# A change to a kernel

A Trainium2 kernel in raw Bass. Each change is traced through the code before it is run; then its result is given, and at the end why.

## The inputs

From the reference program:

~~~python
kernel_name = 'mk_cond_seq_d4_seqx_r8_0c1cfa'
~~~

The reference program's inputs, by name, type and shape:

~~~text
x: float32 [2, 512, 128]
cond_1024: float32 [2, 128]
fside_1x1xSxS_0: float32 [1, 1, 512, 512]
L0_cond_norm_g: float32 [128]
L0_cond_norm_b: float32 [128]
L0_cond_Wq: float32 [128, 128]
L0_cond_bq: float32 [128]
L0_cond_Wk: float32 [128, 128]
L0_cond_bk: float32 [128]
L0_cond_Wv: float32 [128, 128]
L0_cond_bv: float32 [128]
L0_cond_emb_W: float32 [128, 256]
L0_cond_emb_b: float32 [256]
L0_cond_sn_g: float32 [128]
L0_cond_sn_b: float32 [128]
L0_cond_out_W: float32 [128, 128]
L0_cond_out_b: float32 [128]
L1_cond_ada_w: float32 [128, 768]
L1_cond_ada_b: float32 [768]
L1_cond_ssm_w1: float32 [128, 128]
L1_cond_ssm_b1: float32 [128]
L1_cond_ssm_w2: float32 [128, 128]
L1_cond_ssm_b2: float32 [128]
L1_cond_ff_w1: float32 [128, 256]
L1_cond_ff_b1: float32 [256]
L1_cond_ff_w2: float32 [256, 128]
L1_cond_ff_b2: float32 [128]
L2_cond_norm1_g: float32 [128]
L2_cond_norm1_b: float32 [128]
L2_cond_Wq: float32 [128, 128]
L2_cond_Wk: float32 [128, 128]
L2_cond_Wv: float32 [128, 128]
L2_cond_Wo: float32 [128, 128]
L2_cond_norm2_g: float32 [128]
L2_cond_norm2_b: float32 [128]
L2_cond_W1: float32 [128, 512]
L2_cond_W2: float32 [512, 128]
L2_cond_ada_W: float32 [128, 768]
L2_cond_ada_b: float32 [768]
L3_cond_qkv_w: float32 [384, 128]
L3_cond_q_bias: float32 [128]
L3_cond_v_bias: float32 [128]
L3_cond_scale_mul: float32 [1, 16, 1, 1]
L3_cond_proj_w: float32 [128, 128]
L3_cond_proj_b: float32 [128]
L3_cond_fc1_w: float32 [512, 128]
L3_cond_fc1_b: float32 [512]
L3_cond_fc2_w: float32 [128, 512]
L3_cond_fc2_b: float32 [128]
L3_cond_ada_w: float32 [768, 128]
L3_cond_ada_b: float32 [768]
~~~

## The kernel

This version passes the check below. Parts that the changes do not touch are left out, as marked.

~~~python
from contextlib import ExitStack
import numpy as np
import concourse.bass as bass
from concourse import mybir
ALU = mybir.AluOpType
ACT = mybir.ActivationFunctionType
AX = mybir.AxisListType
F32 = mybir.dt.float32
F32R = mybir.dt.float32r
P = 128
B, T, H, DH = 2, 512, 16, 8
TT = T // P
HG = 4
NG = B * H // HG
NE = NG * HG * TT
GB = H // HG
SP = 32
# ... lines 18 to 23 stand in the diff
LAG = 24
LN_EPS = [1e-5, 1e-5, 1e-6, 1e-6, 1e-5, 1e-5, 1e-6, 1e-6]
NLN = len(LN_EPS)
LN_STATE = [0, None, 1, 2, 3, 4, 5, 6]
NMOD = 20
NUP = 7
NO_BIAS = (3, 4)
W_LOADS = [
    [("ones", 128), ("cond", 2), ("scales", 16), ("vec", 100), ("mod0", 256), ("ident", 128), ("blocks", 128), ("l0_q", 128),
     ("l0_k", 128), ("l0_v", 128), ("l0_bq", 128), ("l0_bv", 128), ("l0_o", 128)],
# ... lines 34 to 40 left out
for _name, _n in [("modb", NMOD), ("g", 2 * NLN), ("b", 2 * NLN), ("outb", 2 * NUP), ("eps", NLN), ("bk", 1),
                  ("l1_a", 1), ("l1_c", 2), ("l2_a", 0), ("l3_a", 4), ("l3_bq", 1), ("scale", 1)]:
# ... lines 43 to 45 left out
MLPS = [
    (2, 1, "l1_a", "l1_b", "l1_a", ACT.Gelu, 1),
    (3, 2, "l1_c", "l1_d", "l1_c", ACT.Gelu_apprx_tanh, 2),
# ... lines 49 to 55 stand in the diff
            return ctx.enter_context(nc.sbuf_tensor(name, shape, dt))
        def sem(name):
            return ctx.enter_context(nc.semaphore(name))
        wt, load_of = {}, {}
        tiles = []
        for n, cols in enumerate(W_LOADS):
            tile = sb(f"weights{n}", [P, sum(c for _, c in cols)])
# ... lines 63 to 69 left out
        ones, ident, blocks, sumsel = wt["ones"], wt["ident"], wt["blocks"], wt["sumsel"]
        state = [sb(f"state{k}", [P, B, T]) for k in range(2)]
        state_b = sb("state_b", [P, B, T])
        xc = sb("xc", [P, B, T])
        sq = sb("sq", [P, B, T])
        lnv = sb("lnv", [P, B, T])
        rstd = sb("rstd", [P, B, T])
        xn = sb("xn", [P, B, T])
        xm = sb("xm", [P, B, T])
        hid = sb("hid", [P, 4, B, T])
        silc = sb("silc", [P, 2])
# ... lines 81 to 87 left out
        qs = sb("qs", [P, B, T])
        qd = hid[:, 0]
        qe = hid[:, 1]
        qp = hid[:, 2]
        qmx = sb("qmx", [P, B, TT * H])
        qsum = sb("qsum", [P, B, TT * H])
        kmx = sb("kmx", [P, B, 4])
# ... lines 95 to 100 left out
        qh = [hid[:, t].bitcast(F32R) for t in range(2)]
        ql = [hid[:, 2 + t].bitcast(F32R) for t in range(2)]
        vx = sb("vx", [P, NG, TT, HG, SP])
        qg = [sb(f"qg{u}", [P, T], F32R) for u in range(RING)]
        kg = [sb(f"kg{u}", [P, HG, T], F32R) for u in range(RING)]
        diag = sb("diag", [P, T])
        mx = [sb(f"mx{u}", [P, TT * HG]) for u in range(2)]
        nmx = [sb(f"nmx{u}", [P, TT, 2, HG], F32R) for u in range(2)]
        mrow = [sb(f"mrow{u}", [HG * 2, T], F32R) for u in range(2)]
        prob = [sb(f"prob{n}", [P, 2, T]) for n in range(NPROB // 2)]
        osb = [sb(f"osb{u}", [P, T]) for u in range(2)]
        inv = [sb(f"inv{u}", [P, TT * HG]) for u in range(2)]
        onorm = hid[:, :, :, :].rearrange("p a b t -> p (a b) t")
        junk = [sb(f"junk{n}", [P, T]) for n in range(2)]
        ctxm = junk[0][:, 0:B * P].rearrange("p (b n) -> p b n", b=B)
# ... lines 116 to 130 stand in the diff
        ld_bq, ld_bk = sem("ld_bias_q"), sem("ld_bias_k")
        s_silc, s_modmm, s_mod, s_modok = sem("silu_cond"), sem("mod_products"), sem("mod_steps"), sem("mods_ready")
# ... lines 133 to 136 left out
        s_q0, s_k0, s_v0 = sem("l0_q"), sem("l0_k"), sem("l0_v")
        s_qstep, s_qd, s_qe, s_qp = sem("l0_q_steps"), sem("l0_q_shifted"), sem("l0_q_exp"), sem("l0_q_probs")
        s_kstep, s_kb, s_ke = sem("l0_k_steps"), sem("l0_k_shift"), sem("l0_k_exp")
# ... lines 140 to 142 left out
        s_rows = sem("rows_written")
        s_ones, s_qmul = sem("ones_rows"), sem("scale_clipped")
        att = []
        for a in range(3):
            att.append({n: sem(f"{n}{a}") for n in (
# ... lines 148 to 150 left out
            if a == 1:
                att[a]["b_score"] = sem("b_score1")
# ... lines 153 to 159 stand in the diff
                             "bias_shift_spread", "bias_k_shifted"))
        s_out = sem("out_written")
        def w(name, a=0, n=P):
            return wt[name][:, a:a + n]
# ... lines 164 to 169 left out
        def v1(name, k=0):
            return vec[:, VEC[name] + k:VEC[name] + k + 1]
# ... lines 172 to 176 left out
        def loaded(eng, name):
            eng.wait_ge(ld_w[load_of[name]], 16)
# ... lines 179 to 194 left out
        def _(sp):
            sp.dma_start(state[0][:, 0, :], xT[:, 0, :]).then_inc(ld_x[0], 16)
            sp.dma_start(tiles[0][:], loads[0]).then_inc(ld_w[0], 16)
            sp.dma_start(state[0][:, 1, :], xT[:, 1, :]).then_inc(ld_x[1], 16)
            for n in range(1, len(W_LOADS)):
                sp.dma_start(tiles[n][:], loads[n]).then_inc(ld_w[n], 16)
            sp.dma_start(bk_all[:], bias_k).then_inc(ld_bk, 16)
# ... lines 202 to 229 stand in the diff
                        for t in range(2):
# ... lines 231 to 236 stand in the diff
                    for i in range(NG):
                        if i + 2 < NG:
# ... lines 239 to 249 stand in the diff
            for b in range(B):
                x_ready(sp, NUP, b)
                sp.dma_start(out[:, b, :], state[NUP % 2][:, b, :]).then_inc(s_out, 16)
            sp.wait_ge(s_out, 16 * B)
        @block.tensor
        def _(pe):
            mm = nc.tensor.matmul
            def norm(n):
                for b in range(B):
                    if LN_STATE[n] is None:
                        pe.wait_ge(s_ysb, b + 1)
                        src = ysb
                    else:
                        x_ready(pe, LN_STATE[n], b)
                        src = state[LN_STATE[n] % 2]
                    mm(ps[:, b, :], ones, src[:, b, :], start=True, stop=True).then_inc(s_mean, 1)
                for b in range(B):
                    pe.wait_ge(s_sq, nth(n, b))
                    mm(ps[:, 2 + b, :], ones, sq[:, b, :], start=True, stop=True).then_inc(s_var, 1)
            def mlp(m):
                n, nb, w1, w2, _, _, _ = MLPS[m]
                base = mlp_base[m]
                for b in range(B):
# ... lines 273 to 282 stand in the diff
                for b in range(B):
                    for j in range(nb):
                        pe.wait_ge(s_hid, base + b * nb + j + 1)
                        last = mm(ps[:, b, :], w(w2, j * P), hid[:, j, b, :], start=(j == 0), stop=(j == nb - 1))
                    last.then_inc(s_m2, 1)
            def attention(a):
                s = att[a]
                def softmax(v):
                    s = att[v]
                    ring = 2 * BANKS if v == BOUNDED else BANKS
# ... lines 293 to 299 stand in the diff
                           start=True, stop=True).then_inc(s["a_score"], 1)
                    def turn_max(i):
# ... lines 302 to 306 left out
                        for qt in range(TT):
                            last = nc.tensor.transpose(ps[0:2 * HG, 7, qt * P:(qt + 1) * P],
                                                       nmx[i % 2][:, qt, :, :].rearrange("p t j -> p (t j)").bitcast(F32),
                                                       ident)
                        last.then_inc(s["m_turned"], 1)
                    def score(e):
# ... lines 313 to 319 stand in the diff
                            pe.wait_ge(s["b_exp"], e - ring + 1)
                        mm(ps[:, e % ring, :], kg[i % RING][:, j, kt * P:(kt + 1) * P], qg[i % RING][:],
                           start=True, stop=True).then_inc(s["b_raw"], 1)
                    def values(n):
                        i, kt = n // TT, n % TT
                        if v == BOUNDED:
                            pe.wait_ge(s["dv_biased"], 3 * (n + 1))
                            pe.wait_ge(s["gp_biased"], n + 1)
                        else:
                            pe.wait_ge(s["b_exp"], 4 * n + 4)
                        if kt == 0:
                            pe.wait_ge(att[a]["v_ready"], TT * (1 + i // GB))
                            if v == BOUNDED and i >= 2:
                                pe.wait_ge(s["o_norm"], i - 1)
                            if v != BOUNDED and i >= 1:
                                pe.wait_ge(s["o_copied"], i)
                        for j in range(HG):
                            last = mm(ps[SP * j:SP * (j + 1), out_bank(v, i), :], vx[:, i, kt, j, :], prob_of(4 * n + j),
                                      start=(kt == 0), stop=(kt == TT - 1))
                        last.then_inc(s["pv"], 1)
                    def turn_sums(i):
# ... lines 341 to 345 left out
                        for qt in range(TT):
                            last = mm(ps[:, turn_bank(v, i), qt * HG:(qt + 1) * HG], osb[i % 2][:, qt * P:(qt + 1) * P], sumsel,
                                      start=True, stop=True)
                        last.then_inc(s["o_sum"], 1)
                    def spread(i):
                        pe.wait_ge(s["o_inv"], i + 1)
                        if v != BOUNDED:
                            pe.wait_ge(s["m_row"], min(i + 3, NG))
                        for qt in range(TT):
                            for j in range(HG):
                                wide = inv[i % 2][:, qt * HG + j:qt * HG + j + 1].to_broadcast([P, SP])
                                last = mm(ps[SP * j:SP * (j + 1), turn_bank(v, i), qt * P:(qt + 1) * P], wide, ident, start=True, stop=True)
                        last.then_inc(s["o_spread"], 1)
                    if v != BOUNDED:
                        for n in range(LAG):
                            if n == 20:
                                turn_max(0)
                            a_block(n)
                    back = 13 if v == BOUNDED else ring + 3
                    for e in range(NE + back - 2):
                        i = e // 16
                        if e < NE:
                            score(e)
                        if v != BOUNDED and e + LAG < NE:
                            a_block(e + LAG)
                        if e >= back and (e - back) % 4 == 0:
# ... lines 372 to 377 stand in the diff
                            spread(i - 1)
                        if v == BOUNDED and e % 16 == 3 and 2 <= i:
# ... lines 380 to 382 left out
                    turn_sums(NG - 1)
                    spread(NG - 1)
                    for b in range(B):
                        for g in range(GB):
                            pe.wait_ge(s["o_norm"], b * GB + g + 1)
                            last = mm(ps[:, b, :], w(("l2_o", "l3_o")[a], g * P), onorm[:, b * GB + g, :],
                                      start=(g == 0), stop=(g == GB - 1))
                        last.then_inc(att[a]["proj"], 1)
                if a == 0:
                    for b in range(B):
# ... lines 393 to 399 left out
                        for t in range(TT):
                            last = mm(ps[:, b, t * P:(t + 1) * P], xm[:, b, t * P:(t + 1) * P], w("l2_v"),
                                      start=True, stop=True)
                        last.then_inc(s["v_mm"], 1)
                else:
                    for b in range(B):
                        pe.wait_ge(s_ln, nth(6, b))
                        for n, name in enumerate(("l3_q", "l3_k")):
                            mm(ps[:, 4 + 2 * b + n, :], w(name), xm[:, b, :], start=True, stop=True).then_inc(s["qkv"], 1)
                        for t in range(TT):
                            last = mm(ps[:, b, t * P:(t + 1) * P], xm[:, b, t * P:(t + 1) * P], w("l3_v"),
                                      start=True, stop=True)
# ... lines 412 to 418 stand in the diff
                    by_bound(pe, softmax)
# ... lines 420 to 431 stand in the diff
                    last = mm(ps[:, 4 + b, t * P:(t + 1) * P], xm[:, b, t * P:(t + 1) * P], w("l0_q"), start=True, stop=True)
                last.then_inc(s_q0, 1)
                for t in range(TT):
# ... lines 435 to 440 stand in the diff
                for t in range(TT):
                    last = nc.tensor.transpose(ps[:, 6 + b, t * P:(t + 1) * P], ke[:, b, t * P:(t + 1) * P], ident)
                last.then_inc(s_ktT, 1)
            for b in range(B):
                pe.wait_ge(s_ktok, b + 1)
                pe.wait_ge(s_vtok, b + 1)
                for t in range(TT):
                    last = mm(ps[:, b, 0:P], ktok[:, b, t * P:(t + 1) * P], vtok[:, b, t * P:(t + 1) * P],
                              start=(t == 0), stop=(t == TT - 1))
                last.then_inc(s_ctx, 1)
            for b in range(B):
                pe.wait_ge(s_qp, b + 1)
                for t in range(TT):
                    last = nc.tensor.transpose(ps[:, 4 + b, t * P:(t + 1) * P], qp[:, b, t * P:(t + 1) * P], ident)
                last.then_inc(s_qTp, 1)
            for b in range(B):
                pe.wait_ge(s_qT, b + 1)
                pe.wait_ge(s_ctxm, b + 1)
                mm(ps[:, 2 + b, :], ctxm[:, b, :], qT[:, b, :], start=True, stop=True).then_inc(s_y, 1)
            norm(1)
            for b in range(B):
                pe.wait_ge(s_silh, b + 1)
# ... lines 463 to 472 stand in the diff
            attention(0)
            norm(5)
            mlp(2)
            norm(6)
            loaded(pe, "l3_q")
            attention(1)
            norm(7)
            mlp(3)
# ... lines 481 to 487 stand in the diff
                    if LN_STATE[n] is None:
                        dv.wait_ge(s_ysb, b + 1)
# ... lines 490 to 497 stand in the diff
                    V.tensor_tensor(xn[:, b, :], xc[:, b, :], rstd[:, b, :], ALU.mult).then_inc(s_xnn, 1)
                    dv.wait_ge(s_xnn, nth(n, b))
                    V.tensor_scalar(xm[:, b, :], xn[:, b, :], ln_a[:, n, b:b + 1], ln_b[:, n, b:b + 1],
                                    ALU.mult, ALU.add).then_inc(s_ln, 1)
            def update(k, ready, base):
                for b in range(B):
                    dv.wait_ge(ready, base + b + 1)
                    if k in NO_BIAS:
                        x_ready(dv, k, b)
                        src = state[k % 2]
                    else:
                        dv.wait_ge(s_xb, [0, 1, 2, None, None, 3, 4][k] * 2 + b + 1)
                        src = state_b
                    V.scalar_tensor_tensor(out=state[(k + 1) % 2][:, b, :], in0=ps[:, b, :], scalar=gate[:, k, b:b + 1],
                                           in1=src[:, b, :], op0=ALU.mult, op1=ALU.add).then_inc(s_x, 1)
            def split_pair(s, b, t, src, ready, count):
                dv.wait_ge(ready, count)
                dv.wait_ge(s["hi"], 2 * b + t + 1)
                V.tensor_tensor(ql[t][:, b, :], src, qh[t][:, b, :].bitcast(F32), ALU.subtract).then_inc(s["lo"], 1)
            def attention(a):
                s = att[a]
                if a == 0:
                    for b in range(B):
                        for n, (name, dst) in enumerate((("qcos", xc), ("qsin", sq), ("cos", lnv), ("sin", rstd))):
# ... lines 522 to 542 stand in the diff
                        for t in range(TT):
                            V.tensor_tensor(vx[:, b * GB:(b + 1) * GB, t, :, 0:DH],
# ... lines 545 to 562 stand in the diff
                        i, c = n // 16, n % 16
                        dv.wait_ge(s["a_score"], n + 1)
                        dst = mx[i % 2][:, c:c + 1]
                        bank = ps[:, BANKS + n % BANKS, :]
                        if v == 0:
                            V.tensor_reduce(dst, bank, AX.X, ALU.max).then_inc(s["a_max"], 1)
# ... lines 569 to 596 left out
                    if v != BOUNDED:
# ... lines 598 to 605 left out
                        for e in range(NE - LAG, NE):
                            if v == 1:
                                add_bias(e)
# ... lines 609 to 617 stand in the diff
                    else:
                        for n in range(NE // HG):
# ... lines 620 to 624 left out
                            V.tensor_tensor(pair[:], pair[:], bk_sb[kt].unsqueeze(1).to_broadcast([P, 2, T]),
                                            ALU.mult).then_inc(s["dv_biased"], 2)
                            dv.wait_ge(s["b_exp"], 4 * n + 4)
                            V.tensor_tensor(prob_of(4 * n + 2), prob_of(4 * n + 2), bk_sb[kt],
                                            ALU.mult).then_inc(s["dv_biased"], 1)
# ... lines 630 to 633 left out
                        normalise(NG - 2)
                        invert(NG - 1)
                        normalise(NG - 1)
                if a == 0:
# ... lines 638 to 671 stand in the diff
            V.tensor_scalar(smax[:, 1:2], smax[:, 0:1], float(np.log(BOUND)), None, ALU.is_gt).then_inc(s_flag0, 1)
            dv.wait_ge(ld_w[0], 16)
            V.tensor_copy(ln_a[:, 0, :], vec[:, VEC["g"]:VEC["g"] + 2]).then_inc(s_modok, 1)
            V.tensor_copy(ln_b[:, 0, :], vec[:, VEC["b"]:VEC["b"] + 2]).then_inc(s_modok, 1)
# ... lines 676 to 681 stand in the diff
                            ALU.add).then_inc(s_mod, 1)
            dv.wait_ge(s_mod, 1)
            V.tensor_scalar(scale1[:], mods[:, 0:7, :], 1.0, None, ALU.add).then_inc(s_mod, 1)
            V.tensor_copy(gate[:, 1:NUP, :], mods[:, 14:20, :]).then_inc(s_mod, 1)
            dv.wait_ge(s_mod, 3)
            V.tensor_tensor(ln_a[:, 1:NLN, :], scale1[:],
                            vec[:, VEC["g"] + 2:VEC["g"] + 2 * NLN].rearrange("p (n b) -> p n b", b=B),
                            ALU.mult).then_inc(s_modok, 1)
            V.tensor_tensor(ln_t[:], scale1[:], vec[:, VEC["b"] + 2:VEC["b"] + 2 * NLN].rearrange("p (n b) -> p n b", b=B),
                            ALU.mult).then_inc(s_mod, 1)
            dv.wait_ge(s_modok, 3)
            V.tensor_tensor(gate_b[:], gate[:], vec[:, VEC["outb"]:VEC["outb"] + 2 * NUP].rearrange("p (n b) -> p n b", b=B),
                            ALU.mult).then_inc(s_modok, 1)
# ... lines 695 to 718 stand in the diff
                                ps[:, b, :].rearrange("p (t n) -> p t n", t=TT),
                                wt["l0_bv"].unsqueeze(1).to_broadcast([P, TT, P]), ALU.add).then_inc(s_vtok, 1)
            for b in range(B):
                dv.wait_ge(s_qe, b + 1)
                V.tensor_reduce(qsum[:, b, :], qe[:, b, :].rearrange(h8, d=DH), AX.X, ALU.add).then_inc(s_qstep, 1)
                dv.wait_ge(s_qstep, 2 * b + 5)
                V.reciprocal(qsum[:, b, :], qsum[:, b, :]).then_inc(s_qstep, 1)
                dv.wait_ge(s_qstep, 2 * b + 6)
                V.tensor_tensor(qp[:, b, :].rearrange(h8, d=DH), qe[:, b, :].rearrange(h8, d=DH),
                                qsum[:, b, :].unsqueeze(2).to_broadcast([P, TT * H, DH]), ALU.mult).then_inc(s_qp, 1)
            for b in range(B):
                dv.wait_ge(s_ke, b + 1)
                V.reciprocal(kmx[:, b, 0:1], kmx[:, b, 3:4]).then_inc(s_kstep, 1)
                dv.wait_ge(s_kstep, b + 5)
                dv.wait_ge(s_ctx, b + 1)
                V.scalar_tensor_tensor(out=ctxm[:, b, :], in0=ps[:, b, 0:P], scalar=kmx[:, b, 0:1], in1=blocks,
                                       op0=ALU.mult, op1=ALU.mult).then_inc(s_ctxm, 1)
            for b in range(B):
                dv.wait_ge(s_qTp, b + 1)
                V.tensor_copy(qT[:, b, :], ps[:, 4 + b, :]).then_inc(s_qT, 1)
# ... lines 739 to 747 stand in the diff
            update(3, att[0]["proj"], 0)
            norm(5)
            update(4, s_m2, 4)
            norm(6)
            attention(1)
            update(5, att[1]["proj"], 0)
            norm(7)
            update(6, s_m2, 6)
        @block.scalar
        def _(act):
            A = nc.scalar.activation
            def log_exp_table():
                nc.scalar.preload_act_table_set("natural_log_exp_and_others")
            def norm(n):
                log_exp_table()
                for b in range(B):
                    act.wait_ge(s_xc, nth(n, b))
                    A(sq[:, b, :], xc[:, b, :], ACT.Square).then_inc(s_sq, 1)
                for b in range(B):
                    act.wait_ge(s_var, nth(n, b))
                    A(lnv[:, b, :], ps[:, 2 + b, :], ACT.Ln, bias=v1("eps", n)).then_inc(s_lnv, 1)
                    act.wait_ge(s_lnv, nth(n, b))
                    A(rstd[:, b, :], lnv[:, b, :], ACT.Exp, scale=-0.5).then_inc(s_rstd, 1)
            def mlp(m):
                _, nb, _, _, bias, func, _ = MLPS[m]
                base = mlp_base[m]
                for b in range(B):
                    for j in range(nb):
                        act.wait_ge(s_m1, base + b * nb + j + 1)
                        A(hid[:, j, b, :], ps[:, 4 + (b * nb + j) % 4, :], func,
                          bias=v1(bias, j) if bias else 0.0).then_inc(s_hid, 1)
            def attention(a):
                s = att[a]
                if a == 0:
                    for n in range(4):
# ... lines 783 to 815 stand in the diff
                    def m_row(i):
# ... lines 817 to 819 left out
                        A(mrow[i % 2][:], ps[0:2 * HG, 7, :], ACT.Copy).then_inc(s["m_row"], 1)
# ... lines 821 to 885 left out
            norm(5)
            mlp(2)
            norm(6)
            act.wait_ge(s_qmul, 1)
            attention(1)
            norm(7)
            mlp(3)
        @block.gpsimd
        def _(gp):
# ... lines 895 to 902 stand in the diff
            G.tensor_scalar(qmul[:, 0:1], v1("scale"), float(np.log(100.0)), None, ALU.min).then_inc(s_qmul, 1)
            def biased(k):
                for b in range(B):
                    x_ready(gp, k, b)
                    G.tensor_scalar(state_b[:, b, :], state[k % 2][:, b, :], gate_b[:, k, b:b + 1], None,
                                    ALU.add).then_inc(s_xb, 1)
            def attention(a):
                s = att[a]
# ... lines 911 to 929 left out
def kernel(**inputs):
# ... lines 931 to 956 left out
    mod = np.stack([E[l][:, j] for l, j in order], 1)
# ... lines 958 to 960 left out
        return np.stack([c for c in cols for _ in range(B)], 1)
# ... lines 962 to 983 left out
    qkv = d["L3_cond_qkv_w"].T
    parts = {
# ... lines 986 to 993 left out
        "l3_q": qkv[:, :P], "l3_k": qkv[:, P:2 * P], "l3_v": qkv[:, 2 * P:], "l3_bv": wide(d["L3_cond_v_bias"]),
        "l3_o": strips(d["L3_cond_proj_w"].T), "l3_a": d["L3_cond_fc1_w"].T, "l3_b": blocked(d["L3_cond_fc2_w"].T),
    }
    arrays = {"xT": np.ascontiguousarray(d["x"].transpose(2, 0, 1))}
    for n, cols in enumerate(W_LOADS):
        arrays[f"weights{n}_in"] = np.ascontiguousarray(np.concatenate([parts[name] for name, _ in cols], 1))
# ... lines 1000 to 1009 stand in the diff
~~~

## The check

Each version is built for the chip and then run in the instruction-level simulator with its race detector on. The run must end, and the outputs must be finite and agree with the reference within bounds. A version can fail by a data race, a semaphore race, a deadlock, NaN or inf, wrong values, a read of memory that it has not written, or a refusal by the build. The simulator fills memory that was never written with NaN and refuses most reads of bytes that still belong to an earlier tile.

## Change 1, to the kernel above

~~~diff
--- before.py
+++ after.py
@@ -18,6 +18,7 @@
 SPLIT = 3 * DH
 SHIFT = SPLIT + 2
 RING = 3
+LN_SCALE, ROOT_LN_SCALE = 2.0 ** 16, 2.0 ** 8
 NPROB = 16
 BOUND, BIAS_RANGE = 60.0, 80.0
 BANKS = 3
@@ -49,7 +50,7 @@
     (5, 4, "l2_a", "l2_b", None, ACT.Gelu, 4),
     (7, 4, "l3_a", "l3_b", "l3_a", ACT.Gelu_apprx_tanh, 6),
 ]
-def build(nc, xT, loads, bias_q, bias_k, const_rows, out):
+def build(nc, xT, loads, bias_q, bias_k, rows_q, rows_k, out):
     ctx = ExitStack()
     with ctx:
         def sb(name, shape, dt=F32):
@@ -116,15 +117,16 @@
         bq_sb = wt["mod"][:, 0:TT * T].rearrange("p (q n) -> p q n", q=TT)
         bk_all = sb("bias_k", [P, TT, T])
         bk_sb = [bk_all[:, t, :] for t in range(TT)]
-        qmul = sb("qmul", [P, 2])
+        qmul = sb("qmul", [P, 3])
         flag = sb("flag", [1, 1], mybir.dt.int32)
         smax = sb("smax", [1, 3])
         bmax = sb("bmax", [P, TT])
         bmin = sb("bmin", [P, TT])
         brange = sb("brange", [P, TT])
-        over = sb("over", [P, 2])
+        over = sb("over", [P, 1])
         over_all = sb("over_all", [P, 1])
-        scratch = {(a, t): nc.dram_tensor(f"split_{t}{a}", [NG, HG, SHIFT, T], F32).ap() for a in range(2) for t in "qk"}
+        scratch = {(a, t): nc.dram_tensor(f"split_{t}{a}", [NG, HG, SP if t == "q" else SHIFT, T], F32).ap()
+                   for a in range(2) for t in "qk"}
         ps = ctx.enter_context(nc.psum_tensor("ps", [P, 8, T], F32))
         ld_x = [sem(f"ld_x{b}") for b in range(B)]
         ld_w = [sem(f"ld_w{n}") for n in range(len(W_LOADS))]
@@ -153,7 +155,7 @@
             if a < 2:
                 att[a] |= {n: sem(f"{n}{a}") for n in (
                     "qkv", "rot", "qsum", "hi", "lo", "split_w0", "split_w1", "v_mm", "v_ready", "proj", "t1", "t2", "qf",
-                    "nrm")}
+                    "nrm", "q_scale", "ln")}
         BOUNDED = 2
         s_flag0, s_over, s_flag, s_bmax, s_bshift, s_bdiag, s_bspread, s_bks = (
             sem(n) for n in ("flag_steps", "over_bounds_summed", "flag", "bias_max", "bias_shifted", "bias_diag",
@@ -202,28 +204,30 @@
             sp.wait_ge(s_modmm, 1)
             sp.dma_start(bq_sb, bias_q).then_inc(ld_bq, 16)
             for a in range(2):
-                for t, value in enumerate("qk"):
-                    sp.dma_start(scratch[a, value][:, :, SPLIT:SHIFT, :].rearrange("i j r n -> (i j) r n"),
-                                 const_rows[t]).then_inc(s_rows, 16)
+                for t, rows in (("q", rows_q), ("k", rows_k)):
+                    sp.dma_start(scratch[a, t][:, :, SPLIT:, :].rearrange("i j r n -> (i j) r n"), rows).then_inc(s_rows, 16)
             for a in range(2):
                 s = att[a]
-                for b in range(B):
+                def send(b):
                     for t in range(2):
-                        sp.wait_ge(s["lo"], 2 * b + t + 1)
+                        sp.wait_ge(att[a]["lo"], 2 * b + t + 1)
                         rows = [(qh, 0), (qh, 1), (ql, 2)] if t == 0 else [(qh, 0), (ql, 1), (qh, 2)]
                         for half, r in rows:
                             dst = scratch[a, "qk"[t]][b * GB:(b + 1) * GB, :, r * DH:(r + 1) * DH, :]
                             sp.dma_start(dst.rearrange("g j d n -> (g j) d n"),
-                                         half[t][:, b, :].bitcast(F32)).then_inc(s[f"split_w{b}"], 16)
+                                         half[t][:, b, :].bitcast(F32)).then_inc(att[a][f"split_w{b}"], 16)
                 def groups(v):
                     s = att[v]
                     def stage(i):
                         if i >= RING:
                             sp.wait_ge(s["b_raw"], 16 * (i - RING + 1))
+                        if i % GB == 0:
+                            sp.wait_ge(att[a][f"split_w{i // GB}"], 16 * 6)
+                        done = s[f"stage{i % RING}"]
+                        sp.dma_start(qg[i % RING][:].bitcast(F32),
+                                     scratch[a, "q"][i].rearrange("j r n -> (j r) n")).then_inc(done, 16)
                         for j in range(HG):
                             rows = slice(SP * j, SP * j + SHIFT)
-                            done = s[f"stage{i % RING}"]
-                            sp.dma_start(qg[i % RING][rows, :].bitcast(F32), scratch[a, "q"][i, j]).then_inc(done, 16)
                             sp.dma_start(kg[i % RING][rows, j, :].bitcast(F32), scratch[a, "k"][i, j]).then_inc(done, 16)
                     def stage_m(i):
                         sp.wait_ge(s["m_row"], i + 1)
@@ -231,6 +235,7 @@
                             sp.dma_start(qg[i % RING][SPLIT + t::SP, :].bitcast(F32),
                                          mrow[i % 2][t * HG:(t + 1) * HG, :].bitcast(F32)).then_inc(s[f"mrow_in{i % 2}"], 16)
                     stage(0)
+                    send(1)
                     stage(1)
                     if v != BOUNDED:
                         stage_m(0)
@@ -239,11 +244,10 @@
                             stage(i + 2)
                         if v != BOUNDED and i + 1 < NG:
                             stage_m(i + 1)
-                sp.wait_ge(s["split_w0"], 16 * 6)
-                sp.wait_ge(s["split_w1"], 16 * 6)
+                send(0)
                 sp.wait_ge(s_rows, 64)
                 if a == 0:
-                    sp.wait_ge(s_ones, 6)
+                    sp.wait_ge(s_ones, RING)
                     groups(0)
                 else:
                     by_bound(sp, groups)
@@ -273,10 +277,6 @@
                     pe.wait_ge(s_ln, nth(n, b))
                     for j in range(nb):
                         c = b * nb + j
-                        if m == 1 and c == 2:
-                            pe.wait_ge(s_flag, 1)
-                        if m == 1 and c == 3:
-                            pe.wait_ge(s_bks, TT)
                         if c >= 4:
                             pe.wait_ge(s_hid, base + c - 3)
                         mm(ps[:, 4 + c % 4, :], w(w1, j * P), xm[:, b, :], start=True, stop=True).then_inc(s_m1, 1)
@@ -293,7 +293,7 @@
                     def a_block(n):
                         i, qt, j = n // 16, n % 16 // 4, n % 4
                         if n % 16 == 0:
-                            pe.wait_ge(s[f"stage{i % RING}"], 2 * HG * 16 * (i // RING + 1))
+                            pe.wait_ge(s[f"stage{i % RING}"], (1 + HG) * 16 * (i // RING + 1))
                         if n >= BANKS:
                             pe.wait_ge(s["a_max"], n - BANKS + 1)
                         mm(ps[:, BANKS + n % BANKS, :], qg[i % RING][:, qt * P:(qt + 1) * P], kg[i % RING][:, j, :],
@@ -313,7 +313,7 @@
                         i, kt, j = e // 16, e % 16 // 4, e % 4
                         if e % 16 == 0:
                             if v == BOUNDED:
-                                pe.wait_ge(s[f"stage{i % RING}"], 2 * HG * 16 * (i // RING + 1))
+                                pe.wait_ge(s[f"stage{i % RING}"], (1 + HG) * 16 * (i // RING + 1))
                             else:
                                 pe.wait_ge(s[f"mrow_in{i % 2}"], 32 * (i // 2 + 1))
                         if e >= ring:
@@ -372,6 +372,11 @@
                             values((e - back) // 4)
                         if v != BOUNDED and e % 16 == 11 and i + 1 < NG:
                             turn_max(i + 1)
+                        if v == 0 and e == NE - 8:
+                            pe.wait_ge(s_bdiag, TT)
+                            mm(ps[:, BANKS, :], ones, diag[:], start=True, stop=True).then_inc(s_bspread, 1)
+                            pe.wait_ge(s_flag0, 3)
+                            mm(ps[:, BANKS + 1, 0:1], ones, over_all[:], start=True, stop=True).then_inc(s_over, 1)
                         if v != BOUNDED and e % 16 == 6 and 1 <= i < NG:
                             turn_sums(i - 1)
                         if v != BOUNDED and e % 16 == 14 and 1 <= i < NG:
@@ -412,7 +417,9 @@
                         last.then_inc(s["v_mm"], 1)
                     for n in range(4):
                         pe.wait_ge(s["t1"], n + 1)
-                        mm(ps[:, 4 + n, :], blocks, (xc, sq)[n % 2][:, n // 2, :], start=True, stop=True).then_inc(s["qsum"], 1)
+                        if n >= 2:
+                            pe.wait_ge(s["t2"], n - 1)
+                        mm(ps[:, 2 + n % 2, :], blocks, (xc, sq)[n % 2][:, n // 2, :], start=True, stop=True).then_inc(s["qsum"], 1)
                 if a == 0:
                     softmax(0)
                 else:
@@ -420,12 +427,6 @@
             loaded(pe, "ones")
             pe.wait_ge(s_silc, 1)
             norm(0)
-            for j in range(NMOD):
-                if j == 2:
-                    loaded(pe, "mod")
-                wj = w("mod0", j * P) if j < 2 else w("mod", (j - 2) * P)
-                last = mm(ps[:, 7, 2 * j:2 * j + 2], wj, silc[:], start=True, stop=True)
-            last.then_inc(s_modmm, 1)
             for b in range(B):
                 pe.wait_ge(s_ln, nth(0, b))
                 for t in range(TT):
@@ -435,6 +436,12 @@
                     last = mm(ps[:, b, t * P:(t + 1) * P], xm[:, b, t * P:(t + 1) * P], w("l0_v"), start=True, stop=True)
                 last.then_inc(s_v0, 1)
                 mm(ps[:, 2 + b, :], w("l0_k"), xm[:, b, :], start=True, stop=True).then_inc(s_k0, 1)
+            for j in range(NMOD):
+                if j == 2:
+                    loaded(pe, "mod")
+                wj = w("mod0", j * P) if j < 2 else w("mod", (j - 2) * P)
+                last = mm(ps[:, 7, 2 * j:2 * j + 2], wj, silc[:], start=True, stop=True)
+            last.then_inc(s_modmm, 1)
             pe.wait_ge(s_mod, 1)
             for b in range(B):
                 pe.wait_ge(s_ke, b + 1)
@@ -463,10 +470,6 @@
                 mm(ps[:, b, :], w("l0_o"), silh[:, b, :], start=True, stop=True).then_inc(s_o0, 1)
             norm(2)
             mlp(0)
-            pe.wait_ge(s_bdiag, TT)
-            mm(ps[:, 7, :], ones, diag[:], start=True, stop=True).then_inc(s_bspread, 1)
-            pe.wait_ge(s_flag0, 3)
-            mm(ps[:, 6, 0:1], ones, over_all[:], start=True, stop=True).then_inc(s_over, 1)
             norm(3)
             mlp(1)
             norm(4)
@@ -481,7 +484,7 @@
         @block.vector
         def _(dv):
             V = nc.vector
-            def norm(n, meanwhile=None):
+            def norm(n):
                 for b in range(B):
                     dv.wait_ge(s_mean, nth(n, b))
                     src = ysb if LN_STATE[n] is None else state[LN_STATE[n] % 2]
@@ -490,8 +493,6 @@
                     else:
                         x_ready(dv, LN_STATE[n], b)
                     V.tensor_tensor(xc[:, b, :], src[:, b, :], ps[:, b, :], ALU.subtract).then_inc(s_xc, 1)
-                if meanwhile:
-                    meanwhile()
                 for b in range(B):
                     dv.wait_ge(s_rstd, nth(n, b))
                     dv.wait_ge(s_xc, nth(n, b))
@@ -522,21 +523,14 @@
                             dv.wait_ge(s["qkv"], 4 * b + n + 1)
                             V.tensor_tensor(dst[:, b, :], ps[:, 4 + n, :], wt[name], ALU.mult).then_inc(s["rot"], 1)
                         for t in range(2):
-                            src = (xn, junk[b])[t]
                             dst = xn[:, b, :] if t == 0 else junk[b][:]
                             dv.wait_ge(s["rot"], 4 * b + 2 * t + 2)
                             x1, x2 = ((xc, sq), (lnv, rstd))[t]
                             V.tensor_tensor(dst, x1[:, b, :], x2[:, b, :], ALU.add).then_inc(s["qf"], 1)
-                            split_pair(s, b, t, dst, s["qf"], 2 * b + t + 1)
-                        dv.wait_ge(s["v_mm"], b + 1)
-                        if b == 0:
-                            dv.wait_ge(s_ones, 8)
-                        for t in range(TT):
-                            V.tensor_copy(vx[:, b * GB:(b + 1) * GB, t, :, 0:DH],
-                                          ps[:, b, t * P:(t + 1) * P].rearrange("p (g j d) -> p g j d", g=GB, j=HG)
-                                          ).then_inc(s["v_ready"], 1)
+                        for t in range(2):
+                            split_pair(s, b, t, xn[:, b, :] if t == 0 else junk[b][:], s["qf"], 2 * b + t + 1)
                 else:
-                    for b in range(B):
+                    def values(b):
                         dv.wait_ge(s["v_mm"], b + 1)
                         if b == 0:
                             dv.wait_ge(att[0]["pv"], NE // HG)
@@ -545,18 +539,27 @@
                                             ps[:, b, t * P:(t + 1) * P].rearrange("p (g j d) -> p g j d", g=GB, j=HG),
                                             wt["l3_bv"].rearrange("p (g j d) -> p g j d", g=GB, j=HG),
                                             ALU.add).then_inc(s["v_ready"], 1)
-                    for n in range(4):
-                        b, t = n // 2, n % 2
-                        dv.wait_ge(s["qsum"], n + 1)
-                        V.tensor_scalar((lnv, rstd)[t][:, b, :], ps[:, 4 + n, :], 1e-24, None, ALU.max).then_inc(s["t2"], 1)
-                    for n in range(4):
-                        b, t = n // 2, n % 2
-                        dv.wait_ge(s["nrm"], n + 1)
-                        src = (xn, qs)[t][:, b, :]
-                        dv.wait_ge(s["rot"], n + 1)
-                        V.scalar_tensor_tensor(out=src, in0=src, scalar=(qmul[:, 1:2], 1.0)[t], in1=(lnv, rstd)[t][:, b, :],
-                                               op0=ALU.mult, op1=ALU.mult).then_inc(s["qf"], 1)
-                        split_pair(s, b, t, src, s["qf"], n + 1)
+                    for b in range(B):
+                        for t in range(2):
+                            dv.wait_ge(s["qsum"], 2 * b + t + 1)
+                            V.tensor_scalar((lnv, rstd)[t][:, b, :], ps[:, 2 + t, :], 1e-24, None,
+                                            ALU.max).then_inc(s["t2"], 1)
+                        if b == 0:
+                            dv.wait_ge(s["q_scale"], 1)
+                            V.tensor_scalar(qmul[:, 2:3], qmul[:, 1:2], ROOT_LN_SCALE, None, ALU.mult).then_inc(s["q_scale"], 1)
+                            dv.wait_ge(s["q_scale"], 2)
+                        for t in range(2):
+                            n = 2 * b + t
+                            dv.wait_ge(s["nrm"], n + 1)
+                            if t == 0:
+                                dv.wait_ge(s["rot"], b + 1)
+                            src = xn[:, b, :] if t == 0 else ps[:, 5 + 2 * b, :]
+                            V.scalar_tensor_tensor(out=(xn, qs)[t][:, b, :], in0=src,
+                                                   scalar=(qmul[:, 2:3], ROOT_LN_SCALE)[t], in1=(lnv, rstd)[t][:, b, :],
+                                                   op0=ALU.mult, op1=ALU.mult).then_inc(s["qf"], 1)
+                        for t in range(2):
+                            split_pair(s, b, t, (xn, qs)[t][:, b, :], s["qf"], 2 * b + t + 1)
+                        values(b)
                 def softmax(v):
                     s = att[v]
                     def maximum(n):
@@ -609,9 +612,14 @@
                             if e == NE - 22:
                                 invert(NG - 3)
                             if e == NE - 12:
+                                if v == 0:
+                                    bias_maxima()
+                                    bias_range()
                                 normalise(NG - 3)
                             if e == NE - 6:
                                 invert(NG - 2)
+                        if v == 0:
+                            bias_shift()
                         normalise(NG - 2)
                         invert(NG - 1)
                         normalise(NG - 1)
@@ -638,34 +646,33 @@
                     softmax(0)
                 else:
                     by_bound(dv, softmax)
-            def bias_shift():
+            def bias_maxima():
                 dv.wait_ge(ld_bq, 16)
                 V.tensor_reduce(bmax[:], bq_sb, AX.X, ALU.max).then_inc(s_bmax, 1)
                 dv.wait_ge(s_bmax, 1)
                 for t in range(TT):
                     V.tensor_scalar(diag[:, t * P:(t + 1) * P], ident, bmax[:, t:t + 1], float(P),
                                     ALU.mult, ALU.mult).then_inc(s_bdiag, 1)
+            def bias_range():
                 V.tensor_reduce(bmin[:], bq_sb, AX.X, ALU.min).then_inc(s_bmax, 1)
+                dv.wait_ge(s_bmax, 2)
+                V.tensor_tensor(brange[:], bmax[:], bmin[:], ALU.subtract).then_inc(s_bmax, 1)
+                dv.wait_ge(s_bmax, 3)
+                V.tensor_reduce(over[:], brange[:], AX.X, ALU.max).then_inc(s_bmax, 1)
+                dv.wait_ge(s_bmax, 4)
+                V.tensor_scalar(over_all[:], over[:], BIAS_RANGE, None, ALU.is_gt).then_inc(s_flag0, 1)
+            def bias_shift():
                 for t in range(TT):
-                    dv.wait_ge(s_bmax, 2)
                     V.tensor_scalar(bq_sb[:, t, :], bq_sb[:, t, :], bmax[:, t:t + 1], None,
                                     ALU.subtract).then_inc(s_bshift, 1)
-                V.tensor_tensor(brange[:], bmax[:], bmin[:], ALU.subtract).then_inc(s_bmax, 1)
-                dv.wait_ge(s_bmax, 3)
-                V.tensor_reduce(over[:, 0:1], brange[:], AX.X, ALU.max).then_inc(s_bmax, 1)
-                dv.wait_ge(s_bmax, 4)
-                V.tensor_scalar(over_all[:], over[:, 0:1], BIAS_RANGE, None, ALU.is_gt).then_inc(s_flag0, 1)
-            def choose_path():
-                dv.wait_ge(s_over, 1)
-                V.tensor_tensor(smax[:, 2:3], ps[0:1, 6, 0:1], smax[:, 1:2], ALU.add).then_inc(s_flag0, 1)
-                dv.wait_ge(s_flag0, 4)
-                V.tensor_scalar(flag[:], smax[:, 2:3], 0.0, None, ALU.is_gt).then_inc(s_flag, 1)
-            def bias_shift_k():
-                choose_path()
                 dv.wait_ge(s_bspread, 1)
                 dv.wait_ge(ld_bk, 16)
                 for t in range(TT):
-                    V.tensor_tensor(bk_sb[t], bk_sb[t], ps[:, 7, :], ALU.subtract).then_inc(s_bks, 1)
+                    V.tensor_tensor(bk_sb[t], bk_sb[t], ps[:, BANKS, :], ALU.subtract).then_inc(s_bks, 1)
+                dv.wait_ge(s_over, 1)
+                V.tensor_tensor(smax[:, 2:3], ps[0:1, BANKS + 1, 0:1], smax[:, 1:2], ALU.add).then_inc(s_flag0, 1)
+                dv.wait_ge(s_flag0, 4)
+                V.tensor_scalar(flag[:], smax[:, 2:3], 0.0, None, ALU.is_gt).then_inc(s_flag, 1)
             dv.wait_ge(ld_w[0], 16)
             V.tensor_reduce(smax[:, 0:1], wt["scales"][0:1, :], AX.X, ALU.max).then_inc(s_flag0, 1)
             dv.wait_ge(s_flag0, 1)
@@ -676,6 +683,24 @@
             V.tensor_copy(gate[:, 0, :], wt["cond"]).then_inc(s_modok, 1)
             dv.wait_ge(s_modok, 2)
             norm(0)
+            for b in range(B):
+                dv.wait_ge(s_k0, b + 1)
+                V.tensor_reduce(kmx[:, b, 0:1], ps[:, 2 + b, :], AX.X, ALU.max).then_inc(s_kstep, 1)
+                dv.wait_ge(s_kstep, 2 * b + 1)
+                V.tensor_tensor(kmx[:, b, 1:2], kmx[:, b, 0:1], v1("bk"), ALU.add).then_inc(s_kstep, 1)
+                dv.wait_ge(s_kstep, 2 * b + 2)
+                V.tensor_tensor(kmx[:, b, 2:3], v1("bk"), kmx[:, b, 1:2], ALU.subtract).then_inc(s_kb, 1)
+            h8 = "p (h d) -> p h d"
+            for b in range(B):
+                dv.wait_ge(s_q0, b + 1)
+                V.tensor_tensor(qs[:, b, :].rearrange("p (t n) -> p t n", t=TT),
+                                ps[:, 4 + b, :].rearrange("p (t n) -> p t n", t=TT),
+                                wt["l0_bq"].unsqueeze(1).to_broadcast([P, TT, P]), ALU.add).then_inc(s_qstep, 1)
+                dv.wait_ge(s_qstep, 2 * b + 1)
+                V.tensor_reduce(qmx[:, b, :], qs[:, b, :].rearrange(h8, d=DH), AX.X, ALU.max).then_inc(s_qstep, 1)
+                dv.wait_ge(s_qstep, 2 * b + 2)
+                V.tensor_tensor(qd[:, b, :].rearrange(h8, d=DH), qs[:, b, :].rearrange(h8, d=DH),
+                                qmx[:, b, :].unsqueeze(2).to_broadcast([P, TT * H, DH]), ALU.subtract).then_inc(s_qd, 1)
             dv.wait_ge(s_modmm, 1)
             V.tensor_tensor(mods[:], ps[:, 7, 0:2 * NMOD].rearrange("p (m b) -> p m b", b=B),
                             vec[:, VEC["modb"]:VEC["modb"] + NMOD].unsqueeze(2).to_broadcast([P, NMOD, B]),
@@ -695,24 +720,6 @@
             dv.wait_ge(s_mod, 4)
             V.tensor_tensor(ln_b[:, 1:NLN, :], ln_t[:], mods[:, 7:14, :], ALU.add).then_inc(s_modok, 1)
             for b in range(B):
-                dv.wait_ge(s_k0, b + 1)
-                V.tensor_reduce(kmx[:, b, 0:1], ps[:, 2 + b, :], AX.X, ALU.max).then_inc(s_kstep, 1)
-                dv.wait_ge(s_kstep, 2 * b + 1)
-                V.tensor_tensor(kmx[:, b, 1:2], kmx[:, b, 0:1], v1("bk"), ALU.add).then_inc(s_kstep, 1)
-                dv.wait_ge(s_kstep, 2 * b + 2)
-                V.tensor_tensor(kmx[:, b, 2:3], v1("bk"), kmx[:, b, 1:2], ALU.subtract).then_inc(s_kb, 1)
-            h8 = "p (h d) -> p h d"
-            for b in range(B):
-                dv.wait_ge(s_q0, b + 1)
-                V.tensor_tensor(qs[:, b, :].rearrange("p (t n) -> p t n", t=TT),
-                                ps[:, 4 + b, :].rearrange("p (t n) -> p t n", t=TT),
-                                wt["l0_bq"].unsqueeze(1).to_broadcast([P, TT, P]), ALU.add).then_inc(s_qstep, 1)
-                dv.wait_ge(s_qstep, 2 * b + 1)
-                V.tensor_reduce(qmx[:, b, :], qs[:, b, :].rearrange(h8, d=DH), AX.X, ALU.max).then_inc(s_qstep, 1)
-                dv.wait_ge(s_qstep, 2 * b + 2)
-                V.tensor_tensor(qd[:, b, :].rearrange(h8, d=DH), qs[:, b, :].rearrange(h8, d=DH),
-                                qmx[:, b, :].unsqueeze(2).to_broadcast([P, TT * H, DH]), ALU.subtract).then_inc(s_qd, 1)
-            for b in range(B):
                 dv.wait_ge(s_v0, b + 1)
                 dv.wait_ge(s_var, nth(0, b))
                 V.tensor_tensor(vtok[:, b, :].rearrange("p (t n) -> p t n", t=TT),
@@ -739,9 +746,9 @@
             dv.wait_ge(s_modok, 6)
             norm(1)
             update(0, s_o0, 0)
-            norm(2, bias_shift)
+            norm(2)
             update(1, s_m2, 0)
-            norm(3, bias_shift_k)
+            norm(3)
             update(2, s_m2, 2)
             norm(4)
             attention(0)
@@ -783,33 +790,31 @@
                         b, t = n // 2, n % 2
                         act.wait_ge(s["qf"], n + 1)
                         A(qh[t][:, b, :], xn[:, b, :] if t == 0 else junk[b][:], ACT.Copy).then_inc(s["hi"], 1)
+                        if t == 1:
+                            act.wait_ge(s["v_mm"], b + 1)
+                            act.wait_ge(s_ones, RING + 2)
+                            for tile in range(TT):
+                                A(vx[:, b * GB:(b + 1) * GB, tile, :, 0:DH],
+                                  ps[:, b, tile * P:(tile + 1) * P].rearrange("p (g j d) -> p g j d", g=GB, j=HG),
+                                  ACT.Copy).then_inc(s["v_ready"], 1)
                 else:
                     act.wait_ge(s_ln, nth(6, B - 1))
-                    for n in range(4):
-                        b, t = n // 2, n % 2
-                        act.wait_ge(s["qkv"], n + 1)
-                        if t == 0:
-                            A((xn, qs)[t][:, b, :], ps[:, 4 + n, :], ACT.Identity, bias=v1("l3_bq")).then_inc(s["rot"], 1)
-                        else:
-                            A((xn, qs)[t][:, b, :], ps[:, 4 + n, :], ACT.Copy).then_inc(s["rot"], 1)
-                        act.wait_ge(s["rot"], n + 1)
-                        A((xc, sq)[t][:, b, :], (xn, qs)[t][:, b, :], ACT.Square).then_inc(s["t1"], 1)
-                    for n in range(4):
-                        b, t = n // 2, n % 2
-                        act.wait_ge(s["t2"], n + 1)
-                        A((xc, sq)[t][:, b, :], (lnv, rstd)[t][:, b, :], ACT.Sqrt).then_inc(s["t1"], 1)
-                    log_exp_table()
-                    A(qmul[:, 1:2], qmul[:, 0:1], ACT.Exp).then_inc(s["t1"], 1)
-                    for n in range(4):
-                        b, t = n // 2, n % 2
-                        act.wait_ge(s["t1"], 5 + n)
-                        A((xc, sq)[t][:, b, :], (xc, sq)[t][:, b, :], ACT.Ln).then_inc(s["t1"], 1)
-                        act.wait_ge(s["t1"], 10 + n)
-                        A((lnv, rstd)[t][:, b, :], (xc, sq)[t][:, b, :], ACT.Exp, scale=-1.0).then_inc(s["nrm"], 1)
-                    for n in range(4):
-                        b, t = n // 2, n % 2
-                        act.wait_ge(s["qf"], n + 1)
-                        A(qh[t][:, b, :], (xn, qs)[t][:, b, :], ACT.Copy).then_inc(s["hi"], 1)
+                    A(qmul[:, 1:2], qmul[:, 0:1], ACT.Exp).then_inc(s["q_scale"], 1)
+                    for b in range(B):
+                        for t in range(2):
+                            act.wait_ge(s["qkv"], 2 * b + t + 1)
+                            A((xc, sq)[t][:, b, :], ps[:, 4 + 2 * b + t, :], ACT.Square,
+                              bias=v1("l3_bq") if t == 0 else 0.0).then_inc(s["t1"], 1)
+                        A(xn[:, b, :], ps[:, 4 + 2 * b, :], ACT.Identity, bias=v1("l3_bq")).then_inc(s["rot"], 1)
+                        for t in range(2):
+                            n = 2 * b + t
+                            act.wait_ge(s["t2"], n + 1)
+                            A((xc, sq)[t][:, b, :], (lnv, rstd)[t][:, b, :], ACT.Ln, scale=LN_SCALE).then_inc(s["ln"], 1)
+                            act.wait_ge(s["ln"], n + 1)
+                            A((lnv, rstd)[t][:, b, :], (xc, sq)[t][:, b, :], ACT.Exp, scale=-0.5).then_inc(s["nrm"], 1)
+                        for t in range(2):
+                            act.wait_ge(s["qf"], 2 * b + t + 1)
+                            A(qh[t][:, b, :], (xn, qs)[t][:, b, :], ACT.Copy).then_inc(s["hi"], 1)
                 def softmax(v):
                     s = att[v]
                     ring = 2 * BANKS if v == BOUNDED else BANKS
@@ -895,8 +900,6 @@
             G = nc.gpsimd
             for u in range(RING):
                 G.memset(kg[u][:].bitcast(F32), 0.0).then_inc(s_ones, 1)
-            for u in range(RING):
-                G.memset(qg[u][:].bitcast(F32), 0.0).then_inc(s_ones, 1)
             G.memset(vx[:, :, :, :, DH:DH + 1], 1.0).then_inc(s_ones, 1)
             G.memset(vx[:, :, :, :, DH + 1:SP], 0.0).then_inc(s_ones, 1)
             gp.wait_ge(ld_w[0], 16)
@@ -1000,10 +1003,12 @@
     bias = d["fside_1x1xSxS_0"][0, 0]
     arrays["bias_by_query"] = np.ascontiguousarray(bias.reshape(TT, P, T).transpose(1, 0, 2))
     arrays["bias_by_key"] = np.ascontiguousarray(bias.T.reshape(TT, P, T).transpose(1, 0, 2))
-    arrays["const_rows"] = np.stack([np.zeros((NG * HG, 2, T), f), np.ones((NG * HG, 2, T), f)])
+    arrays["rows_q"] = np.zeros((NG * HG, SP - SPLIT, T), f)
+    arrays["rows_k"] = np.ones((NG * HG, SHIFT - SPLIT, T), f)
     nc = bacc.Bacc("TRN2", target_bir_lowering=False, num_devices=1)
     ap = {n: nc.dram_tensor(n, a.shape, F32, kind="ExternalInput").ap() for n, a in arrays.items()}
     out = nc.dram_tensor("outT", [P, B, T], F32, kind="ExternalOutput").ap()
-    build(nc, ap["xT"], [ap[f"weights{n}_in"] for n in range(len(W_LOADS))], ap["bias_by_query"], ap["bias_by_key"], ap["const_rows"], out)
+    build(nc, ap["xT"], [ap[f"weights{n}_in"] for n in range(len(W_LOADS))], ap["bias_by_query"], ap["bias_by_key"], ap["rows_q"],
+          ap["rows_k"], out)
     r = run_bass_kernel_spmd(nc, [arrays], core_ids=[0])
     return np.ascontiguousarray(r.results[0]["outT"].transpose(1, 2, 0))
~~~

### Trace

1. Hunks in order.
- LN_SCALE constants are added, and build takes rows_q and rows_k.
- qmul becomes [P,3] and over becomes [P,1]. The q scratch has 32 rows, k keeps 26.
- New semaphores are q_scale and ln.
- SP: the constant rows are split by operand, send(b) becomes a function, and stage(i) waits split_w only at i = 0 and 4. qg is staged in one DMA, send(1) sits after stage(0), and the s_ones wait becomes 3.
- PE: the mlp waits on s_flag and s_bks go, and stage counts become 5*16. The bias products move to e == NE-8 in banks 3 and 4. The layer-3 qsum moves to banks 2/3, and the mod products move after q/k/v.
- DV: split order changes, the a=0 v copy leaves DV, and the layer-3 norm is rewritten. The bias work moves into softmax(0), and the k and q steps move before the mods.
- ACT: copies v for a=0, and uses Ln/Exp in place of Sqrt.
- GpSimd: the qg memsets go.
- Host: rows_q and rows_k arrays.

2. Sizes: NG = 8, HG = 4, TT = 4, NE = 128, GB = 4. The q scratch is [8,4,32,512]. rows_q is [32,8,512] into rows 24:32, and rows_k is [32,2,512] into rows 24:26. "(j r) n" of q gives 128 rows for 128 partitions, so qg is fully written without the memset. kg rows 26 to 31 still come from the memset, and those are the first three s_ones increments. The two vx memsets are the fourth and fifth, matching `act.wait_ge(s_ones, RING + 2)`. These agree.

3. Stage counts: one q and four k DMAs, 5*16 = 80 per use of a ring slot. PE waits `(1 + HG) * 16 * (i // RING + 1)`: group 0 waits 80, group 3 waits 160, and group 7 waits 240 on stage1. They match. send(b) makes six DMAs, so 96 on split_w{b}. Groups 4 to 7 read b=1 rows after stage(4) waited on split_w1.

4. Mod products: PE now writes bank 7 after q0/v0/k0, and DV reads it after the k and q steps. Those steps need only s_k0, s_q0 and constants of load 0. PE waits s_mod 1 before the transposes that reach bank 7. No cycle appears.

5. Bias work in softmax(0). DV runs bias_maxima and bias_range at e = 116; PE waits s_bdiag 4 and s_flag0 3 at e = 120. s_flag0 is 2 from the start and over_all makes 3. PE's earlier work needs DV only up to invert(5) and normalise(5). DV's bias_shift follows invert(6), so spread(6) at e = 126 is served. Bank 3 last held a_block(126) and bank 4 a_block(127), whose maxima precede the diag writes on DV. Norm(5) writes bank 3 only after update(3) on DV, which is behind the reads. This closes. The readers of s_bks on ACT stand in left-out lines.

6. Was the removed wait on split_w1 before stage(0) protecting something else? Before, no stage ran until all four lo halves existed, so PE could not enter softmax before DV had finished b=1. Now stage(0) needs only send(0), that is `lo` of 1 and 2, both from b=0.

7. Attention 0, bank 4. For b=1, DV reads `ps[:, 4 + n, :]` into dst with "rot", n = 0 to 3, so banks 4 to 7. These reads come after both split_pair calls of b=0. PE has issued the b=1 products and enters softmax(0). a_block(0) waits stage0 >= 80 and writes bank 3. a_block(1) writes bank 4 and a_block(2) bank 5. The only other wait is `if n >= BANKS: pe.wait_ge(s["a_max"], ...)`, which begins at n = 3. Does anything tie stage0 to rot 5 or 6? The chain is lo 2, six DMAs, split_w0 = 96, stage(0), stage0 = 80. DV's b=1 reads follow lo 2 on DV. Nothing printed joins them. Lines 393 to 399 are left out, but they precede the v products; a wait there for b=1's own rot 5 and 6 would have to sit behind the b=1 products, which does not show in the printed part. So a TensorE write of bank 4 and a VectorE read of bank 4 are unordered.

8. The same question for v in attention 0: ACT reads banks 0 and 1, and score(0) writes bank 0. Score(0) waits mrow_in0, which follows m_row on ACT after the v copies. That pair is ordered.

9. Attention 1, BOUNDED path. Score(e) writes bank e % 6 and at e = 0 waits only stage0 >= 80, hence lo 2 of b=0. DV then still runs values(0), reading bank 0; for b=1 it reads `ps[:, 2 + t, :]` in banks 2 and 3, and later values(1) reads bank 1. PE's last qsum waits are `t2` of 1 and 2, not 3 and 4. The shown score lines wait b_exp only at e >= ring = 6. So score(0) on bank 0, score(1) on bank 1 and score(2) on bank 2 are unordered with DV reads. Values(n) waits v_ready, but only from e = 13 onward, too late for these banks. In time, the two DMA steps cost about 2 us each by the Trainium skill's page "DMA: Bandwidth & Descriptors". The b=1 work is a long alternation of PE, ACT and DV, so real overlap is plausible too.

10. The unbounded path in attention 1 has the same hole: a_block(0) writes bank 3, while the t=1 qsum of b=1 is read there under t2 4. a_max starts at n = 3. Either branch of the flag meets it.

11. Hid reuse: onorm slot 1 is hid[:,0,1], a source of send(1). In BOUNDED, values(12) at e = 61 requires o_norm 2, while PE first waits stage(4) at e = 64. No printed semaphore wait covers completion of send(1) there. The later stage(1) on that queue may imply finished reads, so this one is weaker.

12. Legality: ACT reads PSUM and writes SBUF fp32; DV's scalar_tensor_tensor takes k from PSUM and rstd from SBUF, a single PSUM tensor. Scalar qmul[:,2:3] is written and waited by q_scale 2. Ln with scale 2^16 then Exp with -0.5 gives rsqrt/256, restored by ROOT_LN_SCALE = 256. The values are sound.

13. Weighing: counts, constants and the bias move hold. The early start of stage(0) leaves banks 4 and 5 in attention 0, and banks 0, 2 and 3 in attention 1, written by PE with no order against DV's reads; bank 1 in attention 1 has none either, since values(1) now follows the b=1 splits. By the Trainium skill's page "PSUM — Partial Sum Buffer" such a pair on one bank is a collision as well. The forecast is a data race, first in attention 0's bank 4 or else in attention 1; wrong values would be only its consequence.

Verdict before the run: it fails with a data race (chance of passing: 12 in 100).

### Result

The version failed with a data race.

~~~text
PsumBankConflict: PSUM bank conflict (core 0): PE WRITE(ps) and the earlier DVE READ(ps) both use PSUM bank 4, partitions 0-31, and nothing orders them: the earlier instruction is DVE instruction #83 and engine PE is only synchronized with DVE instructions through #82.
Prior Instruction I-3399 : DVE TensorTensor wait:S[qkv0]>=5 out=[dt.float32@xc_set+512:[[1024, 128], [1, 512]]] in=[dt.float32@ps_set+2048:[[4096, 128], [1, 512]], dt.float32@weights2_set+1024:[[4228, 128], [1, 512]]] op=AluOpType.mult  update:S[rot0]++1
Current Instruction I-491 :  PE Matmult out=[dt.float32@ps_set+2048:[[4096, 128], [1, 512]]] in=[dt.float32r@kg0_set+512:[[2048, 128], [1, 512]], dt.float32r@qg0_set:[[512, 128], [1, 128]]] start_tensor_calc=True stop_tensor_calc=True tile_size=(128, 128) tile_position=(0, 0)  update:S[a_score0]++1
~~~

## Trying a fix

Step 7 found it: Matmult I-491, a_block(1), writes bank 4 while TensorTensor I-3399, DVE #83, waiting qkv0>=5, reads it. Rot0 at 8 orders this. For attention 1, v_ready at 8 orders the pairs of steps 9 and 10, and split_w1 at 96 before normalise(1) orders that of step 11.

~~~diff
--- before.py
+++ after.py
@@ -422,6 +422,8 @@
                         mm(ps[:, 2 + n % 2, :], blocks, (xc, sq)[n % 2][:, n // 2, :], start=True, stop=True).then_inc(s["qsum"], 1)
                 if a == 0:
+                    pe.wait_ge(s["rot"], 4 * B)
                     softmax(0)
                 else:
+                    pe.wait_ge(s["v_ready"], TT * B)
                     by_bound(pe, softmax)
             loaded(pe, "ones")
@@ -626,4 +628,6 @@
                     else:
                         for n in range(NE // HG):
+                            if n == HG:
+                                dv.wait_ge(att[a]["split_w1"], 16 * 6)
                             i, kt = n // TT, n % TT
                             if n == 0:
~~~

Rot 8 follows every DVE read of banks 4 to 7 in attention 0. In attention 1, v_ready 8 comes last on DVE, behind the reads of banks 0 to 3 and 7. Both counts are final, and neither they nor split_w1 at 96 depend on softmax work by PE, so no cycle is expected. The remaining risk is another fault hidden behind the first, likely in left-out lines such as the readers of s_bks. Chance of passing: 77 in 100.

The patched version passed the check.

The run confirms a pass in the simulator; the patched version was not run on a chip. The `rot` wait cures the reported race and gives up PE's start beside b=1's rotations. Neither the `v_ready` nor the `split_w1` wait was tested alone, and the latter's place rests on a loop body left out. "Rot 8 follows every DVE read of banks 4 to 7" holds only before softmax: the maxima read banks 4 and 5 later.

## Why change 1 failed

The rule comes from the message and from the Trainium skill's page "PSUM — Partial Sum Buffer": two engines on one bank and quadrant at once collide, with bad data, so PE's write needs an order after DV's read.

Before the change, SP waited for both split_w0 and split_w1 before any stage. That needed `lo` 4 and so covered all eight rotation reads.

The chip has no ordering here either. The two DMA stages, about 2 us each, likely let this early read finish first, so harm from the named pair is unclear (not run).

The trace in hindsight. The forecast was right, and step 7 decided it.

Step 6 overstates: "PE could not enter softmax before DV had finished b=1". In the old attention 0, DV's v copies for b=1 came after `lo` 4; only its rotation reads were covered.

The attention 1 pairs of steps 9 and 10 were not reached by the failing run. The patched version orders them by the `v_ready` wait; for the unbounded path of step 10, `qf` at 4 would have been enough.

Step 11 rightly calls its pair weaker: when a later descriptor on one engine's queue completes, an earlier one there has finished reading, and the qg DMA of stage(1), behind send(1) on that queue, spans 128 partitions. The patched version makes DV wait for split_w1 on the BOUNDED path, though no run shows that this pair was met. Step 5 left the `s_bks` readers to left-out lines, and step 7 reasoned about lines 393 to 399 unseen.

To carry over. When a wait for all batches is narrowed to the first so that a consumer can start early, list every PSUM bank the consumer can now write early, and check that the later batches' reads of those banks are still ordered before those writes, by a wait of its own or through other engines.
